# Adaptive layer-norm block with 16-head self-attention and integer-weight feed-forward

A Trainium2 kernel in raw Bass, and a series of changes to it. Each change is traced through the code, then its result is given.

The first block builds the modulation vectors, normalises 4096 tokens in eight groups, projects them once per head, and stores twice the projection as three bf16 parts in DRAM, with each token's squared norm per head in `norms`. The second block sets one softmax shift per query and head: a guess from these squared norms while the largest of them is at most `REACH`, and otherwise the exact row maximum from a full pass over the scores. The attention block runs 128 chunks of 512 queries: the tensor queue forms scores less the shift in three PSUM buffers, the scalar queue exponentiates them into a ring of six, and the tensor queue sums values and a ones column in `ps_sums`, which the vector queue copies, the tensor queue folds, and the vector queue divides. The last block applies the output projection, the second normalisation and the feed-forward part. Each engine has its own queue, and counted semaphores order them.

## The inputs

The reference program's inputs, by name, type and shape:

~~~text
L0_attn_x: float32 [1, 4096, 256]
L0_attn_Wq: float32 [16, 16, 16]
L0_attn_Wp: float32 [256, 256]
L0_attn_bp: float32 [256]
L0_ffn_ln_gamma: float32 [256]
L0_ffn_ln_beta: float32 [256]
L0_ffn_fc1_q: int32 [256, 1024]
L0_ffn_fc1_scales: float32 [2, 1024]
L0_ffn_fc1_bias: float32 [1024]
L0_ffn_fc2_q: int32 [1024, 256]
L0_ffn_fc2_scales: float32 [8, 256]
L0_ffn_fc2_bias: float32 [256]
L0_c: float32 [1, 256]
L0_wmod: float32 [256, 1536]
~~~

## The kernel

This version passes the check below. Parts that the changes do not touch are left out, as marked.

~~~python
from contextlib import ExitStack
import concourse.bass as bass
from concourse import mybir
F32, BF16, I32 = mybir.dt.float32, mybir.dt.bfloat16, mybir.dt.int32
ALU = mybir.AluOpType
ACT = mybir.ActivationFunctionType
AX = mybir.AxisListType
P = 128
BANK = 512
N, D = 4096, 256
H, E = 16, 16
F = 1024
EPS = 1e-5
TILES = N // P
DC = D // P
FT = F // P
GT = BANK // P
G = N // BANK
ROWS = 6 * E
STACK = ROWS + 3
NCH = H * G
PAIRS = TILES // 2
UNITS = TILES // 4
S_RING, P_RING, LAG = 3, 6, 2
ALIKE = 64.0
REACH = 120.0
class Scope:
    def __init__(self, ctx, nc, stage):
        self.nc, self.stage, self.stack = nc, stage, ctx.enter_context(ExitStack())
    def take(self, name, words):
        return self.stack.enter_context(self.nc.sbuf_tensor(f"{self.stage}_{name}", [P, words], F32))[:, :]
    def banks(self, name, n):
        return self.stack.enter_context(self.nc.psum_tensor(f"{self.stage}_{name}", [P, n, BANK], F32))[:, :, :]
    def close(self):
        self.stack.close()
RSQRT_STEPS = 12
def rsqrt(dve, y, v, work, step, n):
    shifted, square = work[:, 0, :], work[:, 1, :]
    v_eps = work[:, 2, :]
    k = n * RSQRT_STEPS
    dve.tensor_scalar(v_eps, v, EPS, None, ALU.add).then_inc(step, 1)
    dve.wait_ge(step, k + 1)
    dve.tensor_scalar(shifted.bitcast(I32), v_eps.bitcast(I32), 1, None, ALU.logical_shift_right).then_inc(step, 1)
    dve.wait_ge(step, k + 2)
    dve.tensor_scalar(y.bitcast(I32), shifted.bitcast(I32), -1.0, float(0x5F3759DF), ALU.mult, ALU.add).then_inc(step, 1)
    for i in range(3):
        dve.wait_ge(step, k + (3 + 3 * i))
        dve.tensor_tensor(square, y, y, ALU.mult).then_inc(step, 1)
        dve.wait_ge(step, k + (4 + 3 * i))
        dve.scalar_tensor_tensor(out=square, in0=square, scalar=-0.5, in1=v_eps, op0=ALU.mult, op1=ALU.mult).then_inc(step, 1)
        dve.wait_ge(step, k + (5 + 3 * i))
        dve.scalar_tensor_tensor(out=y, in0=square, scalar=1.5, in1=y, op0=ALU.add, op1=ALU.mult).then_inc(step, 1)
    dve.wait_ge(step, k + RSQRT_STEPS)
def adaln_layer(nc, x, wq_t, wp_t, bp, gamma, beta, fc1_q, fc1_s, fc1_b, fc2_q, fc2_s, fc2_b,
                c_in, wmod, eye, fold, out):
    ctx = ExitStack()
    def sb(name, shape, dt=F32):
        return ctx.enter_context(nc.sbuf_tensor(name, shape, dt))
    def sem(name):
        return ctx.enter_context(nc.semaphore(name))
    with ctx:
        parts_dram = nc.dram_tensor("parts_dram", [3, D, N], BF16, kind="Internal").ap()
        shift_dram = nc.dram_tensor("shift_dram", [3, H, N], BF16, kind="Internal").ap()
        ident = sb("ident", [P, P])
        foldm = sb("foldm", [P, 32])
        values = sb("values", [P, TILES, D])
        att = sb("att", [P, TILES, D])
        w1 = sb("w1", [P, DC, F])
        w2 = sb("w2", [P, FT, D])
        wp = sb("wp", [P, DC, D])
        mod = sb("mod", [P, 6, D])
        mod_col = sb("mod_col", [P, 4])
        bp_ga = sb("bp_ga", [P, D])
        b2_gb = sb("b2_gb", [P, D])
        gamma_col = sb("gamma_col", [P, DC])
        beta_col = sb("beta_col", [P, DC])
        b1_col = sb("b1_col", [P, FT])
        norms = sb("norms", [P, TILES, H])
        shifts = sb("shifts", [P, TILES, H])
        carried = sb("carried", [P, 2])
        def carry(pool):
            pool.tensor_tensor(carried[:, 1:2], foldm[:, 0:1], foldm[:, 0:1], ALU.mult)
        a = Scope(ctx, nc, "start")
        wmod_sb = a.take("wmod_sb", DC * 6 * D).rearrange("p (k m) -> p k m", k=DC)
        w1_int = a.take("w1_int", DC * F).bitcast(I32).rearrange("p (k f) -> p k f", k=DC)
# ... lines 86 to 119 left out
        ps_col = a.banks("col", 1)[:, 0, 0:4]
        with nc.Block() as block:
            @block.sync
            def _(sp):
                sp.dma_start(silu_c[:, 0, :], c_in).then_inc(c_loaded, 16)
                sp.dma_start(wmod_sb, wmod.rearrange("(k p) m -> p k m", p=P)).then_inc(wmod_in, 16)
                sp.dma_start(x_in[:, 0:GT, :], x_v[:, 0:GT, :]).then_inc(x0_loaded, 16)
                sp.dma_start(ident[:, :], eye).then_inc(const_in, 16)
                sp.dma_start(foldm[:, :], fold).then_inc(const_in, 16)
                sp.wait_ge(diag_zero, 1)
                for h in range(H):
                    k, r = divmod(h, H // DC)
                    sp.dma_start(wq_diag[E * r:E * r + E, k, E * r:E * r + E], wq_t[h]).then_inc(wq_in, 16)
                for g in range(1, G):
                    sp.dma_start(x_in[:, GT * g:GT * g + GT, :], x_v[:, GT * g:GT * g + GT, :]).then_inc(x_loaded, 16)
                sp.dma_start(w1_int, fc1_q.rearrange("(k p) f -> p k f", p=P)).then_inc(weights_in, 16)
                sp.dma_start(w2_int, fc2_q.rearrange("(k p) f -> p k f", p=P)).then_inc(weights_in, 16)
                sp.dma_start(wp[:, :, :], wp_t.rearrange("(k p) f -> p k f", p=P)).then_inc(weights_in, 16)
                sp.dma_start(w1_scale, fc1_s.partition_broadcast(P)).then_inc(weights_in, 16)
                sp.dma_start(w2_scale, fc2_s.partition_broadcast(P)).then_inc(weights_in, 16)
                sp.dma_start(bp_ga[:, :], bp.partition_broadcast(P)).then_inc(weights_in, 16)
                sp.dma_start(b2_gb[:, :], fc2_b.partition_broadcast(P)).then_inc(weights_in, 16)
                sp.dma_start(gamma_col[:, :], gamma).then_inc(weights_in, 16)
                sp.dma_start(beta_col[:, :], beta).then_inc(weights_in, 16)
                sp.dma_start(b1_col[:, :], fc1_b).then_inc(weights_in, 16)
                with sp.Fori(0, G) as g:
                    sp.wait_ge(part_c, g + 1)
                    for k in range(DC):
                        sp.dma_start(parts_dram[:, k * P:(k + 1) * P, bass.ds(g * BANK, BANK)].rearrange("s p n -> p s n"),
                                     q_parts[:, :, k, :]).then_inc(parts_stored, 16)
                sp.wait_ge(parts_stored, 16 * DC * G)
                sp.wait_ge(weights_in, 160)
            @block.gpsimd
            def _(pool):
                pool.wait_ge(const_in, 32)
                pool.memset(wq_diag, 0.0).then_inc(diag_zero, 1)
                pool.memset(ones, 1.0).then_inc(c_step, 1)
                with pool.Fori(0, G) as g:
                    pool.wait_ge(rest_ab, g + 1)
                    carry(pool)
                    pool.tensor_copy(q_parts[:, 1, :, :], q_rest).then_inc(part_b, 1)
                    pool.wait_ge(part_b, g + 1)
                    pool.tensor_tensor(q_parts[:, 2, :, :], q_rest, q_parts[:, 1, :, :], ALU.subtract).then_inc(part_c, 1)
                    pool.wait_ge(v_copied, g + 1)
                    pool.wait_ge(norms_ready, g)
                    v_now = values[:, bass.ds(g * GT, GT), :]
                    pool.tensor_tensor(q_sq.rearrange("p (t d) -> p t d", t=GT), v_now, v_now, ALU.mult).then_inc(sq_ready, 1)
            @block.scalar
            def _(act):
                act.wait_ge(c_loaded, 16)
                act.activation(silu_c[:, 1, :], silu_c[:, 0, :], ACT.Exp, scale=-1.0).then_inc(c_exp, 1)
                for i in range(3):
                    act.wait_ge(mod_mm, i + 1)
                    act.activation(mod[:, 2 * i:2 * i + 2, :], ps_mod.rearrange("p (s d) -> p s d", s=2), ACT.Copy).then_inc(mod_copied, 1)
                act.wait_ge(col_ready, 2)
                with act.Fori(0, G) as g:
                    act.wait_ge(z_turned, g + 1)
                    act.wait_ge(q_tok_mm, g)
                    for k in range(DC):
                        last = act.activation(h_feat[:, k, :], ps_turn[:, k, :], ACT.Identity,
                                              bias=mod_col[:, k:k + 1], scale=mod_col[:, 2 + k:3 + k])
                    last.then_inc(h_ready, 1)
                    act.wait_ge(q_feat_mm, g + 1)
                    act.wait_ge(parts_stored, g * (16 * DC))
                    act.activation(q_parts[:, 0, :, :], ps_qf, ACT.Copy, scale=2.0).then_inc(part_a, 1)
                    act.wait_ge(q_tok_mm, g + 1)
                    act.activation(values[:, bass.ds(g * GT, GT), :],
                                   ps_qt.rearrange("p b (t d) -> p (b t) d", d=D), ACT.Copy).then_inc(v_copied, 1)
            @block.tensor
            def _(pe):
                pe.wait_ge(wide_ready, 1)
                pe.wait_ge(wmod_in, 16)
                for i in range(3):
                    if i:
                        pe.wait_ge(mod_copied, i)
                    for k in range(DC):
                        last = pe.matmul(ps_mod, silu_wide[:, k, :], wmod_sb[:, k, i * BANK:(i + 1) * BANK],
                                         start=(k == 0), stop=(k == DC - 1))
                    last.then_inc(mod_mm, 1)
                for j in range(4):
                    for k in range(DC):
                        last = pe.matmul(ps_col[:, j:j + 1], wmod_sb[:, k, j * P:(j + 1) * P], silu_c[:, 3, k:k + 1],
                                         start=(k == 0), stop=(k == DC - 1))
                last.then_inc(col_mm, 1)
                pe.wait_ge(const_in, 32)
                pe.wait_ge(wq_in, 16 * H)
                with pe.Fori(0, G) as g:
                    pe.wait_ge(z_ready, g + 1)
                    pe.wait_ge(h_ready, g)
                    for k in range(DC):
                        for t in range(GT):
                            last = pe.transpose(ps_turn[:, k, t * P:(t + 1) * P], z_tok[:, t, k * P:(k + 1) * P], ident[:, :])
                    last.then_inc(z_turned, 1)
                    pe.wait_ge(h_ready, g + 1)
                    pe.wait_ge(rest_ab, g)
                    for k in range(DC):
                        last = pe.matmul(ps_qf[:, k, :], wq_diag[:, k, :], h_feat[:, k, :], start=True, stop=True)
                    last.then_inc(q_feat_mm, 1)
                    pe.wait_ge(v_copied, g)
                    for t in range(GT):
                        for k in range(DC):
                            col = (t % 2) * D + k * P
                            last = pe.matmul(ps_qt[:, t // 2, col:col + P], h_feat[:, k, t * P:(t + 1) * P], wq_diag[:, k, :],
                                             start=True, stop=True)
                    last.then_inc(q_tok_mm, 1)
            @block.vector
            def _(dve):
                dve.wait_ge(c_exp, 1)
                dve.tensor_scalar(silu_c[:, 2, :], silu_c[:, 1, :], 1.0, None, ALU.add).then_inc(c_step, 1)
                dve.wait_ge(c_step, 2)
                dve.reciprocal(silu_c[:, 1, :], silu_c[:, 2, :]).then_inc(c_step, 1)
                dve.wait_ge(c_step, 3)
                dve.tensor_tensor(silu_c[:, 3, :], silu_c[:, 0, :], silu_c[:, 1, :], ALU.mult).then_inc(c_step, 1)
                dve.wait_ge(c_step, 4)
                for k in range(DC):
                    last = dve.tensor_scalar(silu_wide[:, k, :], ones, silu_c[:, 3, k:k + 1], None, ALU.mult)
                last.then_inc(wide_ready, 1)
                def normalise(g):
# ... lines 238 to 248 left out
                    for t in range(GT):
                        last = dve.tensor_scalar(z_tok[:, t, :], x_in[:, bass.ds(g * GT + t, 1), :].rearrange("p a d -> p (a d)"),
                                                 moments[:, t, 0:1], rstd[:, t:t + 1], ALU.subtract, ALU.mult)
                    last.then_inc(z_ready, 1)
                def split_and_norms(g):
                    dve.wait_ge(part_a, g + 1)
                    dve.wait_ge(part_c, g)
                    dve.scalar_tensor_tensor(out=q_rest, in0=ps_qf, scalar=2.0, in1=q_parts[:, 0, :, :],
                                             op0=ALU.mult, op1=ALU.subtract).then_inc(rest_ab, 1)
                    dve.wait_ge(sq_ready, g + 1)
                    dve.tensor_reduce(norms[:, bass.ds(g * GT, GT), :], q_sq.rearrange("p (t h e) -> p t h e", t=GT, h=H),
                                      AX.X, ALU.add).then_inc(norms_ready, 1)
                dve.wait_ge(x0_loaded, 16)
                normalise(0)
                dve.wait_ge(col_mm, 1)
                dve.tensor_copy(mod_col[:, 0:2], ps_col[:, 0:2]).then_inc(col_ready, 1)
                dve.tensor_scalar(mod_col[:, 2:4], ps_col[:, 2:4], 1.0, None, ALU.add).then_inc(col_ready, 1)
                dve.wait_ge(x_loaded, 16 * (G - 1))
                with dve.Fori(0, G - 1) as g:
                    normalise(g + 1)
                    split_and_norms(g)
                split_and_norms(G - 1)
                dve.wait_ge(mod_copied, 3)
                gates = mod[:, 2:6:3, :]
                dve.tensor_scalar(sign, gates, 0.0, 2.0, ALU.is_ge, ALU.mult).then_inc(mod_step, 1)
                dve.tensor_scalar(negated, gates, -1.0, None, ALU.mult).then_inc(mod_step, 1)
                dve.wait_ge(mod_step, 2)
                dve.tensor_scalar(sign, sign, -1.0, None, ALU.add).then_inc(mod_step, 1)
                dve.tensor_tensor(negated, negated, gates, ALU.max).then_inc(mod_step, 1)
                dve.wait_ge(mod_step, 4)
                dve.scalar_tensor_tensor(out=gates, in0=negated, scalar=0.25, in1=sign, op0=ALU.max, op1=ALU.mult).then_inc(mod_step, 1)
                dve.tensor_scalar(mod[:, 4, :], mod[:, 4, :], 1.0, None, ALU.add).then_inc(mod_step, 1)
                dve.wait_ge(mod_step, 6)
                dve.tensor_scalar(sign[:, 0, :], mod[:, 5, :], 0.5, None, ALU.mult).then_inc(mod_step, 1)
                dve.wait_ge(mod_step, 7)
                dve.wait_ge(weights_in, 160)
                dve.tensor_tensor(bp_ga[:, :], bp_ga[:, :], mod[:, 2, :], ALU.mult).then_inc(w_step, 1)
                dve.tensor_tensor(b2_gb[:, :], b2_gb[:, :], sign[:, 0, :], ALU.mult).then_inc(w_step, 1)
                for k in range(DC):
                    dve.tensor_tensor(wp[:, k, :], wp[:, k, :], mod[:, 2, :], ALU.mult).then_inc(w_step, 1)
                dve.scalar_tensor_tensor(out=w1[:, :, :], in0=w1_int, scalar=-128.0, in1=w1_scale,
                                         op0=ALU.add, op1=ALU.mult).then_inc(w_step, 1)
                dve.scalar_tensor_tensor(out=w2[:, :, :], in0=w2_int, scalar=-128.0, in1=w2_scale,
                                         op0=ALU.add, op1=ALU.mult).then_inc(w_step, 1)
                dve.wait_ge(w_step, 6)
                for k in range(FT):
                    dve.tensor_tensor(w2[:, k, :], w2[:, k, :], sign[:, 0, :], ALU.mult).then_inc(w_step, 1)
                dve.wait_ge(w_step, 6 + FT)
        a.close()
# ... lines 298 to 310 left out
        shift_parts = a.take("shift_parts", 3 * BANK // 2).bitcast(BF16).rearrange("p (s n) -> p s n", s=3)
        top_step, top_turned, top_bc, guess_step, fits_ready = (sem(n) for n in (
            "top_step", "top_turned", "top_bc", "guess_step", "fits_ready"))
        root_done = sem("root_done")
        max_stacks, row_scores, head_max = sem("max_stacks"), sem("row_scores"), sem("head_max")
        half_free = [sem("half_free0"), sem("half_free1")]
        shift_set, shift_turned, split_step, shift_stored = (sem(n) for n in (
            "shift_set", "shift_turned", "split_step", "shift_stored"))
        def load_stacks(eng, head, slot, done, with_shift):
            rows = bass.ds(head * E, E)
            def put(stack, first, count, src):
                eng.dma_start(stack[first:first + count, bass.ds(slot, 1), :].rearrange("p a n -> p (a n)"), src).then_inc(done, 16)
            for block_row, part in enumerate((0, 0, 0, 1, 1, 2)):
                put(stack_k, block_row * E, E, parts_dram[part, rows, :])
            for block_row, part in enumerate((0, 1, 2, 0, 1, 0)):
                put(stack_q, block_row * E, E, parts_dram[part, rows, :])
            if with_shift:
                for part in range(3):
                    put(stack_q, ROWS + part, 1, shift_dram[part, bass.ds(head, 1), :])
        ps_half = [a.banks("half0", 4), a.banks("half1", 4)]
        turned = ps_half[0][:, 0, :]
        FILL, FILL_SHIFT = 16 * 12, 16 * 15
        with nc.Block() as block:
            @block.sync
            def _(sp):
                sp.wait_ge(fits_ready, 1)
                with sp.If(sp.value_load(fits[0:1, 0:1], min_val=0, max_val=1) == 0):
                    load_stacks(sp, 0, 0, max_stacks, False)
                    sp.wait_ge(max_stacks, FILL)
                    load_stacks(sp, 1, 1, max_stacks, False)
                    with sp.Fori(2, H) as h:
                        sp.wait_ge(row_scores, (h - 1) * (2 * TILES) + 1)
                        load_stacks(sp, h, h % 2, max_stacks, False)
                    sp.wait_ge(max_stacks, FILL * H)
                sp.wait_ge(split_step, 5)
                dst = shift_dram.rearrange("s h (o t n) -> t s h o n", t=TILES // 4, n=P)
                for t in range(TILES // 4):
                    for part in range(3):
                        sp.dma_start(dst[t, part], shift_parts[H * t:H * (t + 1), part, :].rearrange("h (o n) -> h o n", o=4))\
                          .then_inc(shift_stored, 16)
                sp.wait_ge(shift_stored, 16 * 3 * TILES // 4)
            @block.tensor
            def _(pe):
                pe.wait_ge(top_step, 2)
                pe.transpose(turned[0:H, 0:P], top_wide, ident[:, :]).then_inc(top_turned, 1)
                pe.wait_ge(top_step, 4)
                pe.matmul(ps_half[0][:, 1, 0:H], ones16[0:H, :], top_diag[0:H, :], start=True, stop=True).then_inc(top_bc, 1)
                pe.wait_ge(fits_ready, 1)
                with pe.If(pe.value_load(fits[0:1, 0:1], min_val=0, max_val=1) == 0):
                    with pe.Fori(0, H) as h:
                        with pe.Fori(0, TILES) as t:
                            pe.wait_ge(max_stacks, (h + 1) * FILL)
                            for half in range(2):
                                pe.wait_ge(half_free[half], h * TILES + t)
                                for j in range(4 * half, 4 * half + 4):
                                    last = pe.matmul(ps_half[half][:, j % 4, :],
                                                     stack_k[0:ROWS, bass.ds(h % 2, 1), bass.ds(t * P, P)].rearrange("p a n -> p (a n)"),
                                                     stack_q[0:ROWS, bass.ds(h % 2, 1), j * BANK:(j + 1) * BANK].rearrange("p a n -> p (a n)"),
                                                     start=True, stop=True)
                                last.then_inc(row_scores, 1)
                pe.wait_ge(shift_set, 1)
                for o in range(4):
                    last = pe.transpose(turned[:, o * P:(o + 1) * P], shift_now[:, o * P:(o + 1) * P], ident[:, :])
                last.then_inc(shift_turned, 1)
            @block.gpsimd
            def _(pool):
                pool.memset(ones16, 1.0).then_inc(top_step, 1)
            @block.scalar
            def _(act):
                act.wait_ge(guess_step, 1)
                act.activation(shifts[:, :, :], shifts[:, :, :], ACT.Sqrt, scale=16.0).then_inc(root_done, 1)
            @block.vector
            def _(dve):
                dve.wait_ge(top_step, 1)
                dve.tensor_reduce(top_wide, norms[:, :, :].rearrange("p t h -> p h t"), AX.X, ALU.max).then_inc(top_step, 1)
                dve.wait_ge(top_turned, 1)
                dve.tensor_reduce(top_by_head[0:H, :], turned[0:H, 0:P], AX.X, ALU.max).then_inc(top_step, 1)
                dve.wait_ge(top_step, 3)
                dve.tensor_scalar(top_diag[0:H, :], ident[0:H, 0:H], top_by_head[0:H, 0:1], None, ALU.mult).then_inc(top_step, 1)
                dve.wait_ge(top_bc, 1)
                dve.tensor_copy(top_wide, ps_half[0][:, 1, 0:H]).then_inc(top_step, 1)
                dve.wait_ge(top_step, 5)
                dve.tensor_tensor(shifts[:, :, :], norms[:, :, :], top_wide.unsqueeze(1).broadcast_to([P, TILES, H]), ALU.mult).then_inc(guess_step, 1)
                dve.tensor_reduce(peak, top_wide, AX.X, ALU.max).then_inc(top_step, 1)
                dve.wait_ge(top_step, 6)
                dve.tensor_scalar(fits, peak, REACH, None, ALU.is_le).then_inc(fits_ready, 1)
                dve.wait_ge(root_done, 1)
                dve.tensor_scalar(shifts[:, :, :], shifts[:, :, :], -ALIKE, None, ALU.add).then_inc(guess_step, 1)
                dve.wait_ge(guess_step, 2)
                dve.wait_ge(fits_ready, 1)
                with dve.If(dve.value_load(fits[0:1, 0:1], min_val=0, max_val=1) == 0):
                    with dve.Fori(0, H) as h:
                        with dve.Fori(0, TILES) as t:
                            for half in range(2):
                                dve.wait_ge(row_scores, h * (2 * TILES) + t * 2 + (half + 1))
                                dve.tensor_reduce(half_max[:, bass.ds(t, 1), half:half + 1], ps_half[half],
                                                  AX.XY, ALU.max).then_inc(half_free[half], 1)
                        for half in range(2):
                            dve.wait_ge(half_free[half], h * TILES + TILES)
                        dve.tensor_reduce(shifts[:, :, bass.ds(h, 1)], half_max, AX.X, ALU.max).then_inc(head_max, 1)
                        dve.wait_ge(head_max, h + 1)
                dve.tensor_copy(shift_now, shifts[:, :, :].rearrange("p t h -> p (t h)")).then_inc(shift_set, 1)
                dve.wait_ge(shift_turned, 1)
                dve.tensor_copy(shift_parts[:, 0, :], turned).then_inc(split_step, 1)
                dve.wait_ge(split_step, 1)
                dve.tensor_tensor(shift_rest, turned, shift_parts[:, 0, :], ALU.subtract).then_inc(split_step, 1)
                dve.wait_ge(split_step, 2)
                dve.tensor_copy(shift_parts[:, 1, :], shift_rest).then_inc(split_step, 1)
                dve.wait_ge(split_step, 3)
                dve.tensor_tensor(shift_rest, shift_rest, shift_parts[:, 1, :], ALU.subtract).then_inc(split_step, 1)
                dve.wait_ge(split_step, 4)
                dve.tensor_copy(shift_parts[:, 2, :], shift_rest).then_inc(split_step, 1)
        a.close()
        a = Scope(ctx, nc, "attend")
        probs = [a.take(f"probs{i}", 2 * BANK).rearrange("p (b n) -> p b n", b=2) for i in range(P_RING)]
        v_now = [a.take(f"v_now{i}", TILES * 32).rearrange("p (t e) -> p t e", t=TILES) for i in range(3)]
        sums_sb = a.take("sums_sb", BANK)
        inverse = a.take("inverse", GT)
        minus_set, v_filled, stacks_in = sem("minus_set"), sem("v_filled"), sem("stacks_in")
        scores_ready, exps_done, units_done = sem("scores_ready"), sem("exps_done"), sem("units_done")
        v_ready, sums_copied, folded, inverse_ready, chunk_done = (sem(n) for n in (
            "v_ready", "sums_copied", "folded", "inverse_ready", "chunk_done"))
        ps_scores = [a.banks(f"scores{i}", 2) for i in range(S_RING)]
        ps_sums, ps_fold = a.banks("sums", 1)[:, 0, :], a.banks("fold", 1)[:, 0, :]
        def chunks(eng, body):
            body(0, 0)
            with eng.Fori(0, (NCH - 2) // 3) as b:
                for r in range(3):
                    body(b * 3 + (r + 1), (r + 1) % 3)
            body(NCH - 1, (NCH - 1) % 3)
        with nc.Block() as block:
            @block.sync
            def _(sp):
                load_stacks(sp, 0, 0, stacks_in, True)
                sp.wait_ge(stacks_in, FILL_SHIFT)
                load_stacks(sp, 1, 1, stacks_in, True)
                with sp.Fori(2, NCH // G) as h:
                    sp.wait_ge(scores_ready, (h - 1) * (G * PAIRS) + 1)
                    load_stacks(sp, h, h % 2, stacks_in, True)
                sp.wait_ge(stacks_in, FILL_SHIFT * (NCH // G))
            @block.gpsimd
            def _(pool):
                pool.memset(stack_k[ROWS:STACK, :, :], -1.0).then_inc(minus_set, 1)
                pool.wait_ge(minus_set, 1)
                for i in range(3):
                    pool.memset(v_now[i], 0.0).then_inc(v_filled, 1)
                    pool.wait_ge(v_filled, 2 * i + 1)
                    pool.memset(v_now[i][:, :, E:E + 1], 1.0).then_inc(v_filled, 1)
                    pool.wait_ge(v_filled, 2 * i + 2)
                def copy_values(c, r):
                    if not isinstance(c, int) or c >= 3:
                        pool.wait_ge(v_ready, c)
                        pool.wait_ge(units_done, c * UNITS - 2 * UNITS)
                        carry(pool)
                    pool.tensor_copy(v_now[r][:, :, 0:E], values[:, :, bass.ds((c // G) * E, E)]).then_inc(v_ready, 1)
                copy_values(0, 0)
                copy_values(1, 1)
                copy_values(2, 2)
                with pool.Fori(1, (NCH - 2) // 3) as b:
                    for r in range(3):
                        copy_values(b * 3 + r, r)
                copy_values(NCH - 2, (NCH - 2) % 3)
                copy_values(NCH - 1, (NCH - 1) % 3)
            @block.scalar
            def _(act):
                def exps(c, r):
                    for k in range(PAIRS):
                        act.wait_ge(scores_ready, c * PAIRS + (k + 1))
                        slot = (4 * r + k) % P_RING
                        if k % 2 == 0 and (not isinstance(c, int) or c or k >= P_RING):
                            act.wait_ge(units_done, c * UNITS + (k - P_RING) // 2 + 1)
                        act.activation(probs[slot], ps_scores[(r + k) % S_RING], ACT.Exp).then_inc(exps_done, 1)
                chunks(act, exps)
            @block.tensor
            def _(pe):
                pe.wait_ge(minus_set, 1)
                pe.wait_ge(v_filled, 6)
                def scores(c, r, k):
                    if not isinstance(c, int) or c or k >= S_RING:
                        pe.wait_ge(exps_done, c * PAIRS + (k - S_RING + 1))
                    slot = bass.ds((c // G) % 2, 1)
                    for b in range(2):
                        t = 2 * k + b
                        last = pe.matmul(ps_scores[(r + k) % S_RING][:, b, :],
                                         stack_k[0:STACK, slot, t * P:(t + 1) * P].rearrange("p a n -> p (a n)"),
                                         stack_q[0:STACK, slot, bass.ds((c % G) * BANK, BANK)].rearrange("p a n -> p (a n)"),
                                         start=True, stop=True)
                    last.then_inc(scores_ready, 1)
                def weigh(c, r, u):
                    if u == 0:
                        pe.wait_ge(v_ready, c + 1)
                        pe.wait_ge(sums_copied, c)
                    pe.wait_ge(exps_done, c * PAIRS + (2 * u + 2))
                    for q in range(4):
                        t = 4 * u + q
                        slot = (4 * r + t // 2) % P_RING
                        last = pe.matmul(ps_sums[32 * q:32 * q + 32, :], v_now[r][:, t, :], probs[slot][:, t % 2, :],
                                         start=(u == 0), stop=(u == UNITS - 1))
                    last.then_inc(units_done, 1)
                def fold_quarters(c):
                    pe.wait_ge(sums_copied, c + 1)
                    pe.wait_ge(chunk_done, c)
                    for t in range(GT):
                        last = pe.matmul(ps_fold[:, 32 * t:32 * t + E + 1], sums_sb[:, t * P:(t + 1) * P], foldm[:, 0:E + 1],
                                         start=True, stop=True)
                    last.then_inc(folded, 1)
                def chunk(c, r):
                    head_start = c // G
                    pe.wait_ge(stacks_in, (head_start + 1) * FILL_SHIFT)
                    before = c - 1
                    for u in range(UNITS):
                        scores(c, r, 2 * u)
                        scores(c, r, 2 * u + 1)
                        if u >= LAG:
                            weigh(c, r, u - LAG)
                        elif not isinstance(c, int) or c:
                            weigh(before, (r - 1) % 3, u - LAG + UNITS)
                        if u == LAG + 1 and (not isinstance(c, int) or c):
                            fold_quarters(before)
                chunks(pe, chunk)
                for u in range(UNITS - LAG, UNITS):
                    weigh(NCH - 1, (NCH - 1) % 3, u)
                fold_quarters(NCH - 1)
            @block.vector
            def _(dve):
                def copy_sums(c):
                    dve.wait_ge(units_done, c * UNITS + UNITS)
                    dve.wait_ge(folded, c)
                    dve.tensor_copy(sums_sb, ps_sums).then_inc(sums_copied, 1)
                def divide(c):
                    res = ps_fold[:, 0:GT * 32].rearrange("p (t e) -> p t e", t=GT)
                    dve.wait_ge(folded, c + 1)
                    dve.reciprocal(inverse, res[:, :, E]).then_inc(inverse_ready, 1)
                    dve.wait_ge(inverse_ready, c + 1)
                    dve.tensor_tensor(att[:, bass.ds((c % G) * GT, GT), bass.ds((c // G) * E, E)], res[:, :, 0:E],
                                      inverse.unsqueeze(2).broadcast_to([P, GT, E]), ALU.mult).then_inc(chunk_done, 1)
                copy_sums(0)
                with dve.Fori(1, NCH) as c:
                    divide(c - 1)
                    copy_sums(c)
                divide(NCH - 1)
                dve.wait_ge(chunk_done, NCH)
        a.close()
        stacks.close()
        a = Scope(ctx, nc, "out")
        def tok(name):
            return a.take(name, GT * D).rearrange("p (t d) -> p t d", t=GT)
# ... lines 558 to 579 left out
        def wide(v):
            return v.unsqueeze(1).broadcast_to([P, GT, D])
        with nc.Block() as block:
            @block.sync
            def _(sp):
                for g in range(G):
                    sp.dma_start(x_res[:, GT * g:GT * g + GT, :], x_v[:, GT * g:GT * g + GT, :]).then_inc(xr_in, 16)
                with sp.Fori(0, G // 2) as b:
                    for r in range(2):
                        g = b * 2 + r
                        sp.wait_ge(y_ready, g + 1)
                        sp.dma_start(out_v[:, bass.ds(g * GT, GT), :], y_out[r]).then_inc(y_stored[r], 16)
                for r in range(2):
                    sp.wait_ge(y_stored[r], 16 * (G // 2))
            @block.gpsimd
            def _(pool):
                pool.wait_ge(xr_in, 16 * G)
                with pool.Fori(0, G // 2) as b:
                    for r in range(2):
                        g = b * 2 + r
                        pool.wait_ge(att_turned, g)
                        carry(pool)
                        pool.tensor_copy(att_now, att[:, bass.ds(g * GT, GT), :]).then_inc(att_copied, 1)
                        xr = x_res[:, bass.ds(g * GT, GT), :]
                        pool.tensor_tensor(xr, xr, wide(bp_ga[:, :]), ALU.add).then_inc(xb_ready, 1)
                        pool.wait_ge(scaled, g + 1)
                        pool.tensor_tensor(hid, hid, wide(mod[:, 3, :]), ALU.add).then_inc(hid_ready, 1)
                        pool.wait_ge(hid_ready, g + 1)
                        pool.tensor_tensor(mix, hid, wide(mod[:, 5, :]), ALU.mult).then_inc(mix_ready, 1)
                        pool.wait_ge(mix_ready, g * 3 + 1)
                        pool.tensor_tensor(mix, mix, wide(b2_gb[:, :]), ALU.add).then_inc(mix_ready, 1)
                        pool.wait_ge(mix_ready, g * 3 + 2)
                        pool.wait_ge(y_ready, b * 2)
                        pool.tensor_tensor(base[r], mix, x1, ALU.add).then_inc(mix_ready, 1)
            @block.scalar
            def _(act):
                def turn_att(g):
                    act.wait_ge(att_turned, g + 1)
                    act.wait_ge(proj_mm, g)
                    act.activation(att_feat, ps_turn, ACT.Copy).then_inc(af_ready, 1)
                def turn_z2(g):
                    act.wait_ge(z2_turned, g + 1)
                    act.wait_ge(up_mm, g * FT)
                    for k in range(DC):
                        last = act.activation(ffn_in[:, k, :], ps_turn[:, k, :], ACT.Identity,
                                              bias=beta_col[:, k:k + 1], scale=gamma_col[:, k:k + 1])
                    last.then_inc(fi_ready, 1)
                def silus(g):
                    for f in range(FT):
                        act.wait_ge(up_mm, g * FT + (f + 1))
                        if f == 0:
                            act.wait_ge(down_mm, g)
                        act.activation(hidden[:, f, :], ps_up[f % 2], ACT.Silu, bias=b1_col[:, f:f + 1])\
                           .then_inc(act_done, 1)
                turn_att(0)
                turn_z2(0)
                with act.Fori(0, G - 1) as g:
                    turn_att(g + 1)
                    silus(g)
                    turn_z2(g + 1)
                silus(G - 1)
            @block.tensor
            def _(pe):
# ... lines 643 to 656 left out
                def turn(g):
                    pe.wait_ge(z2_ready, g + 1)
                    pe.wait_ge(af_ready, g + 1)
                    for k in range(DC):
                        for t in range(GT):
                            last = pe.transpose(ps_turn[:, k, t * P:(t + 1) * P], z2[:, t, k * P:(k + 1) * P], ident[:, :])
                    last.then_inc(z2_turned, 1)
# ... lines 664 to 680 left out
                turn(0)
                with pe.Fori(0, G - 1) as g:
                    project(g + 1)
                    up(g)
# ... lines 685 to 689 left out
            def _(dve):
                def stats_of(src, r, n):
                    for t in range(GT):
                        last = dve.bn_stats(st2[:, t, :], src[:, t, :])
                    last.then_inc(n_stats, 1)
                    dve.wait_ge(n_stats, n + 1)
                    dve.memset(carrier2, 0.0)
                    for t in range(GT):
                        last = dve.bn_aggr(mo2[:, r, t, :], st2[:, t, :])
                    last.then_inc(n_mom, 1)
                    dve.wait_ge(n_mom, n + 1)
                    rsqrt(dve, rs2[:, r, :], mo2[:, r, :, 1], rsqrt_work2, n_rstd, n)
                def middle(g):
                    dve.wait_ge(proj_mm, g + 1)
                    dve.wait_ge(xb_ready, g + 1)
                    dve.wait_ge(mix_ready, g * 3)
                    dve.tensor_tensor(x1, ps_proj.rearrange("p b (t d) -> p (b t) d", d=D), x_res[:, bass.ds(g * GT, GT), :],
                                      ALU.add).then_inc(x1_ready, 1)
                    dve.wait_ge(x1_ready, g + 1)
                    dve.wait_ge(z2_turned, g)
                    stats_of(x1, 0, g * 2)
                    for t in range(GT):
                        last = dve.tensor_scalar(z1[:, t, :], x1[:, t, :], mo2[:, 0, t, 0:1], rs2[:, 0, t:t + 1], ALU.subtract, ALU.mult)
                    last.then_inc(z1_ready, 1)
                    dve.wait_ge(z1_ready, g + 1)
                    dve.tensor_tensor(hid, z1, wide(mod[:, 4, :]), ALU.mult).then_inc(scaled, 1)
                    dve.wait_ge(hid_ready, g + 1)
                    stats_of(hid, 1, g * 2 + 1)
                    dve.wait_ge(scaled, g + 1)
                    for t in range(GT):
                        last = dve.tensor_scalar(z2[:, t, :], hid[:, t, :], mo2[:, 1, t, 0:1], rs2[:, 1, t:t + 1], ALU.subtract, ALU.mult)
                    last.then_inc(z2_ready, 1)
                def finish(g, r, b):
                    dve.wait_ge(down_mm, g + 1)
                    dve.wait_ge(mix_ready, g * 3 + 3)
                    dve.wait_ge(y_stored[r], b * 16)
                    dve.tensor_tensor(y_out[r], ps_down.rearrange("p b (t d) -> p (b t) d", d=D), base[r], ALU.add)\
                       .then_inc(y_ready, 1)
                middle(0)
                with dve.Fori(0, G // 2 - 1) as b:
                    for r in range(2):
                        middle(b * 2 + (r + 1))
                        finish(b * 2 + r, r, b)
                middle(G - 1)
                finish(G - 2, 0, G // 2 - 1)
                finish(G - 1, 1, G // 2 - 1)
_INS = ['L0_attn_x', 'L0_attn_Wq', 'L0_attn_Wp', 'L0_attn_bp', 'L0_ffn_ln_gamma', 'L0_ffn_ln_beta', 'L0_ffn_fc1_q',
        'L0_ffn_fc1_scales', 'L0_ffn_fc1_bias', 'L0_ffn_fc2_q', 'L0_ffn_fc2_scales', 'L0_ffn_fc2_bias', 'L0_c', 'L0_wmod']
def kernel(**inputs):
    import numpy as np
    import concourse.bacc as bacc
    from concourse.bass_utils import run_bass_kernel_spmd
    arrays = {name: np.ascontiguousarray(inputs[name]) for name in _INS}
# ... lines 743 to 747 left out
    arrays["fold"] = np.ascontiguousarray(np.tile(np.eye(32, dtype=np.float32), (4, 1)))
    nc = bacc.Bacc("TRN2", target_bir_lowering=False, num_devices=1)
    args = [nc.dram_tensor(name, a.shape, mybir.dt.from_np(a.dtype), kind="ExternalInput").ap() for name, a in arrays.items()]
    out = nc.dram_tensor("out", (1, N, D), F32, kind="ExternalOutput").ap()
# ... lines 752 to 755 left out
~~~

## The check

Each version is built for the chip and then run in the instruction-level simulator with its race detector on. The run must end, and the outputs must be finite and agree with the reference within bounds. A version can fail by a data race (a PSUM bank conflict among them), a semaphore race, a deadlock, NaN or inf, wrong values, a read of memory that it has not written, or a refusal by the build. The simulator fills memory that was never written with NaN and refuses most reads of bytes that still belong to an earlier tile.

## Change 1, to the kernel above

~~~diff
--- before.py
+++ after.py
@@ -22,7 +22,6 @@
 PAIRS = TILES // 2
 UNITS = TILES // 4
 S_RING, P_RING, LAG = 3, 6, 2
-ALIKE = 64.0
 REACH = 120.0
 class Scope:
     def __init__(self, ctx, nc, stage):
@@ -378,7 +377,7 @@
             @block.scalar
             def _(act):
                 act.wait_ge(guess_step, 1)
-                act.activation(shifts[:, :, :], shifts[:, :, :], ACT.Sqrt, scale=16.0).then_inc(root_done, 1)
+                act.activation(shifts[:, :, :], shifts[:, :, :], ACT.Sqrt, scale=4.0).then_inc(root_done, 1)
             @block.vector
             def _(dve):
                 dve.wait_ge(top_step, 1)
@@ -395,7 +394,8 @@
                 dve.wait_ge(top_step, 6)
                 dve.tensor_scalar(fits, peak, REACH, None, ALU.is_le).then_inc(fits_ready, 1)
                 dve.wait_ge(root_done, 1)
-                dve.tensor_scalar(shifts[:, :, :], shifts[:, :, :], -ALIKE, None, ALU.add).then_inc(guess_step, 1)
+                dve.scalar_tensor_tensor(out=shifts[:, :, :], in0=norms[:, :, :], scalar=2.0, in1=shifts[:, :, :],
+                                         op0=ALU.mult, op1=ALU.add).then_inc(guess_step, 1)
                 dve.wait_ge(guess_step, 2)
                 dve.wait_ge(fits_ready, 1)
                 with dve.If(dve.value_load(fits[0:1, 0:1], min_val=0, max_val=1) == 0):
@@ -444,10 +444,10 @@
                 load_stacks(sp, 0, 0, stacks_in, True)
                 sp.wait_ge(stacks_in, FILL_SHIFT)
                 load_stacks(sp, 1, 1, stacks_in, True)
-                with sp.Fori(2, NCH // G) as h:
+                with sp.Fori(2, H) as h:
                     sp.wait_ge(scores_ready, (h - 1) * (G * PAIRS) + 1)
                     load_stacks(sp, h, h % 2, stacks_in, True)
-                sp.wait_ge(stacks_in, FILL_SHIFT * (NCH // G))
+                sp.wait_ge(stacks_in, FILL_SHIFT * H)
             @block.gpsimd
             def _(pool):
                 pool.memset(stack_k[ROWS:STACK, :, :], -1.0).then_inc(minus_set, 1)
~~~

The change replaces the guessed shift, a scaled root less `ALIKE`, with a root at `scale=4.0` plus twice `norms`, drops `ALIKE`, and writes two bounds with `H`. Two things are to be checked: whether the new `shifts` keep every row's `probs` and `ps_sums` finite and its sum nonzero for any `peak` up to `REACH`, and whether the in-place `scalar_tensor_tensor` on `shifts` is ordered by `root_done` and `guess_step`.

`q_parts` holds the projection at `scale=2.0`, so a score is 4 q_i·q_j. `norms` holds n = |q_i|², and `top_wide` the head's largest, T. With a = √n and b = √T, the root gives 2ab and the new line makes the shift 2ab + 2a². No score of the row exceeds 4ab, so exponents are at most 2ab − 2a² ≤ T/2. The query's own token scores 4a², so the largest exponent is at least 2a² − 2ab ≥ −T/2. With T up to 120 that is 60 and −60: 4096 times exp(60) is about 5e29, and exp(−60) about 9e-27, both normal fp32. A larger `peak` makes `fits` 0, and exact maxima overwrite `shifts`.

The product into `shifts` raises `guess_step` to 1, `scalar` waits for that, and its root raises `root_done` to 1. The new instruction follows `dve.wait_ge(root_done, 1)`, reads and writes `shifts` at matching elements, and raises `guess_step` to 2, which the vector queue awaits before `shift_now` or the `If`. `H` equals `NCH // G`, 16.

Verdict: it passes the check.

Result: the version passed the check.

## Change 2, on top of change 1

~~~diff
--- before.py
+++ after.py
@@ -377,7 +377,7 @@
             @block.scalar
             def _(act):
                 act.wait_ge(guess_step, 1)
-                act.activation(shifts[:, :, :], shifts[:, :, :], ACT.Sqrt, scale=4.0).then_inc(root_done, 1)
+                act.activation(shifts[:, :, :], shifts[:, :, :], ACT.Sqrt, scale=16.0).then_inc(root_done, 1)
             @block.vector
             def _(dve):
                 dve.wait_ge(top_step, 1)
~~~

The change raises the `scale` of the `ACT.Sqrt` activation on `shifts` from 4.0 to 16.0 and keeps the later addition of twice `norms`. Two things are to be checked: whether each row's largest score less its shift stays high enough for a nonzero sum in `ps_sums` before `reciprocal`, and whether the `REACH` test on `peak` sends every input outside the guess's safe range to the exact maximum.

A score is 4 q_i·q_j, since `q_parts` carries `scale=2.0`; `norms` holds n = |q_i|² and `top_wide` the head's largest, T. With a = √n and b = √T, the root is now 4ab and the shift 4ab + 2a². No score of the row exceeds 4ab, so every exponent is at most −2a² = −2n. In fp32 the exponential of a number below about −104 is zero. A query with n above 52 therefore gets 4096 zeros in `probs`, and the ones column `E` of `v_now` sums them to zero in `ps_sums`. `sums_sb` and `ps_fold` carry that zero to `res[:, :, E]`, and `dve.reciprocal(inverse, res[:, :, E])` writes an infinity.

`fits` compares only `peak` with `REACH`, 120. For any `peak` from 53 to 120 it is 1, the `If` body is skipped, and the guess stays. At the token that sets `peak`, every exponent is then at most −2T, between −106 and −240. The test admits peaks more than twice as large as the guess can serve, so `inverse` is not finite.

Verdict: it produces NaN or inf.

Result: the version produced NaN or inf.

~~~text
NonfiniteError: attend_inverse has 2608 nonfinite elements, 31.8359375%
~~~

## Change 3, to the kernel above

~~~diff
--- before.py
+++ after.py
@@ -378,7 +378,7 @@
             @block.scalar
             def _(act):
                 act.wait_ge(guess_step, 1)
-                act.activation(shifts[:, :, :], shifts[:, :, :], ACT.Sqrt, scale=16.0).then_inc(root_done, 1)
+                act.activation(shifts[:, :, :], shifts[:, :, :], ACT.Sqrt, scale=4.0).then_inc(root_done, 1)
             @block.vector
             def _(dve):
                 dve.wait_ge(top_step, 1)
~~~

The change lowers the `scale` of the `ACT.Sqrt` activation on `shifts` from 16.0 to 4.0 and keeps the later subtraction of `ALIKE`. Two things are to be checked: whether each score less its shift stays low enough for `ACT.Exp` into `probs` and the sums in `ps_sums` to be finite, and whether the `REACH` test on `peak` sends every input outside the guess's safe range to the exact maximum.

A score is 4 q_i·q_j, since `q_parts` carries `scale=2.0`; `norms` holds n = |q_i|² and `top_wide` the head's largest, T. With a = √n and b = √T, the root is now 2ab, so the shift is 2ab − 64, while a score can reach 4ab. The exponent can reach 2ab + 64, and at the token that holds T its own score gives exactly 4T − 2T + 64 = 2T + 64. In fp32 an exponential overflows above about 88.7, which is passed from T = 12.4. The first activation of the attention block already reads diagonal scores: `ps_scores[0]` pairs keys 0 to 255 with queries 0 to 511, so each of the first 256 tokens meets itself there with exponent 4a² − 2ab + 64. Wherever that passes 88.7, `ACT.Exp` writes an infinity into `probs`, before any sum in `ps_sums`.

`fits` is 1 for every `peak` up to `REACH`, 120, where 2T + 64 is 304. The `If` body with the exact maximum is skipped for the whole range from 12.4 to 120. The halved root no longer bounds the scores, and with 64 already added to every exponent, an excess of about 24.7 over that root is enough to overflow.

Verdict: it produces NaN or inf.

Result: the version produced NaN or inf.

~~~text
NonfiniteError: dt.float32@attend_scores0_set:[[1024, 128], [1, 1024]]_acted has 49 nonfinite elements, 0.037384033203125%
~~~
